# A change to a kernel

A Trainium2 kernel in raw Bass. Each change is traced through the code before it is run; then its result is given, and at the end why.

## The inputs

From the reference program:

~~~python
kernel_name = 'mk_adaln_attn_ffn_d1_seqx_r8_1b65b6'
~~~

The reference program's inputs, by name, type and shape:

~~~text
x: float32 [4, 256, 128]
cond_1024: float32 [4, 128]
L0_cond_w_q: float32 [128, 128]
L0_cond_b_q: float32 [128]
L0_cond_w_k: float32 [128, 128]
L0_cond_b_k: float32 [128]
L0_cond_w_v: float32 [128, 128]
L0_cond_b_v: float32 [128]
L0_cond_w_o: float32 [128, 128]
L0_cond_b_o: float32 [128]
L0_cond_w_f1: float32 [128, 512]
L0_cond_b_f1: float32 [512]
L0_cond_w_f2: float32 [512, 128]
L0_cond_b_f2: float32 [128]
L0_cond_w_ada: float32 [128, 768]
L0_cond_b_ada: float32 [768]
L0_attn_W_dq: float32 [128, 32]
L0_attn_W_uq: float32 [32, 128]
L0_attn_W_dkv: float32 [128, 32]
L0_attn_W_uk: float32 [32, 128]
L0_attn_W_uv: float32 [32, 128]
L0_attn_W_o: float32 [128, 128]
L0_cond2_Wx: float32 [128, 512]
L0_cond2_Wh: float32 [128, 512]
L0_cond2_b: float32 [512]
L0_ffn_w1: float32 [128, 512]
L0_ffn_b1: float32 [512]
L0_ffn_w2: float32 [512, 128]
L0_ffn_b2: float32 [128]
~~~

## The kernel

This version passes the check below. Parts that the changes do not touch are left out, as marked.

~~~python
import math
from contextlib import ExitStack
import concourse.bass as bass
from concourse import mybir
ALU = mybir.AluOpType
ACT = mybir.ActivationFunctionType
AX = mybir.AxisListType
F32 = mybir.dt.float32
F16 = mybir.dt.float16
BF16 = mybir.dt.bfloat16
B, S, D, H = 4, 256, 128, 16
HD = D // H
FF = 512
P = 128
HALVES = S // P
TILES = B * HALVES
GROUP = 4
NG = H // GROUP
FC = FF // P
VP = 32
LN_EXP = "natural_log_exp_and_others"
TANH_EXP = "exp_and_others"
EPS = 1e-7
MAX_TANH_ARG = 1.0 - 1e-5
CLIP = math.atanh(0.9999899864196777)
LN_EPS = 1e-6
TINY = EPS * EPS
SERIES_TO = 0.25
def _beta(a, b):
    return math.exp(math.lgamma(a) + math.lgamma(b) - math.lgamma(a + b))
HEADS_UP = _beta(HD / 2, 0.5) / _beta(D / 2, 0.5)
SCALE = 1.0 / math.sqrt(HD)
MASKED = -1e30
QK_SCALE = 1024.0
SLOTS = 4
STEPS = 32
CHUNKS = S // STEPS
GW = 4 * B
H_SCALE = 4096.0
W_SCALE = 16.0
A_SCALE = H_SCALE * W_SCALE
def adaln_attention_lstm_ffn(nc, x, cond, w_q, b_q, w_k, b_k, w_v, b_v, w_o, b_o, w_f1, b_f1, w_f2, b_f2,
                             w_ada, b_ada, W_dq, W_uq, W_dkv, W_uk, W_uv, W_o, Wx, Wh, b_g, w1, b1, w2, b2, out):
    with ExitStack() as ctx:
        def sb(name, shape, dt=F32):
            return ctx.enter_context(nc.sbuf_tensor(name, shape, dt))
        def ps(name, shape, dt=F32):
            return ctx.enter_context(nc.psum_tensor(name, shape, dt))
        def sem(name):
            return ctx.enter_context(nc.semaphore(name))
        ident = sb("ident", [P, P])
# ... lines 52 to 54 left out
        ones = sb("ones", [1, P])
# ... lines 56 to 69 left out
        bf2 = sb("bf2", [P, D])
        wd = sb("wd", [P, 2, 32])
        wu = sb("wu", [64, 2, D])
        wdT = sb("wdT", [64, P])
        w_mla = sb("w_mla", [P, 3, D])
        wo_m = sb("wo_m", [P, D])
        wx = sb("wx", [P, 4, D])
        wh = sb("wh", [P, 4, D])
        bg = sb("bg", [1, 4, D])
        wha = sb("wha", [P, 4, D], F16)
        whb = sb("whb", [P, 4, D], F16)
        w1s = sb("w1s", [P, FF])
        b1s = sb("b1s", [P, FC])
        w2s = sb("w2s", [P, FC, D])
        b2s = sb("b2s", [1, D])
        x_tb = sb("x_tb", [P, CHUNKS, D])
        x_tm = sb("x_tm", [P, TILES, D])
        ta = sb("ta", [P, TILES, D])
        tb = sb("tb", [P, TILES, D])
        v_tm = sb("v_tm", [P, TILES, D])
        x1_tm = sb("x1_tm", [P, TILES, D])
        o_tm = sb("o_tm", [P, TILES, D])
        vT = sb("vT", [P, TILES, P])
        q_tm = sb("q_tm", [P, 3, TILES, H, HD])
# ... lines 94 to 104 left out
        p_mla = sb("p_mla", [P, 2, 512])
# ... lines 106 to 114 left out
        hn_t = tb[:].rearrange("p t n -> p (t n)")[:, 512:512 + 3 * TILES * H]
        mx = sb("mx", [P, 2, GROUP])
        pt_mla = q_sq[:].rearrange("p a t h d -> p (a t h d)")[:, 1024:2048].rearrange("p (a n) -> p a n", a=2)
        gates = sb("gates", [P, 2, 5 * B])
        so = sb("so", [P, 2, B])
        pr = sb("pr", [P, 2, 2 * B])
        th = sb("th", [P, 2, B])
# ... lines 122 to 124 left out
        hist = v_tm[:].rearrange("p t n -> p (t n)").rearrange("p (t b) -> p t b", b=B)
        gel = ta[:].rearrange("p (a f) n -> p a f n", a=2)
        o_sb = tb[:, 0:2, :]
        x1T = vT[:].rearrange("p t n -> p (t n)")
        oT = qT[:].rearrange("p t n -> p (t n)")
        bank = ps("bank", [P, 8, 512])
        ld_x = sem("ld_x")
# ... lines 132 to 136 left out
        ld_xtb = sem("ld_xtb")
        consts = sem("consts")
# ... lines 139 to 183 left out
        f1_norm = sem("f1_norm")
# ... lines 185 to 190 left out
        co_ready = sem("co_ready")
# ... lines 192 to 200 left out
        mv_ready = sem("mv_ready")
# ... lines 202 to 209 left out
        mo_normed = sem("mo_normed")
        moT_mm = sem("moT_mm")
        moT_ready = sem("moT_ready")
        x1_mm = sem("x1_mm")
        x1_ready = sem("x1_ready")
        w_ready = sem("w_ready")
        h_ready = sem("h_ready")
        hb_ready = sem("hb_ready")
# ... lines 218 to 221 left out
        c_new = sem("c_new")
# ... lines 223 to 232 left out
        def doubled(a):
            return a.unsqueeze(2).to_broadcast([P, TILES * H, 2, HD])
# ... lines 235 to 237 left out
        def row(a):
            return a.rearrange("(a n) -> a n", a=1)
        def spread(a):
            return row(a).partition_broadcast(P).rearrange("p a n -> p (a n)") if len(row(a).partition_broadcast(P).shape) == 3 else row(a).partition_broadcast(P)
        def column(a, c):
            return a.rearrange("(c p) -> p c", c=c)
        def flat(a):
            return a.rearrange("p t n -> p (t n)")
        UNITS = [(0, g, b, 0) for g in range(NG) for b in range(B)]
        UNITS += [(1, g, b, i) for g in range(NG) for b in range(B) for i in range(2)]
        GROUPS = [(half, g, b) for half in range(HALVES) for g in range(NG) for b in range(B)]
        FIRST_UNITS = B * NG
        SECOND_UNITS = 2 * B * NG
        ADA_PARTS = ((0, 2 * D), (2 * D, 6 * D))
        INPUTS_AT = {STEPS - 4: (0, 3), STEPS - 3: (3, 6), STEPS - 2: (6, 8)}
        free_steps = [t for t in range(S) if t % STEPS not in INPUTS_AT]
        slot_of = {t: divmod(i, 3) for i, t in enumerate(free_steps)}
        NO_SLOT = (S, 0)
        TAIL_FROM = free_steps[3 * (SECOND_UNITS + 3) + 2]
        FFN_FROM = S // 2
        FFN_EVERY = 16
        def group_of(m):
            return m if m < FIRST_UNITS else FIRST_UNITS + (m - FIRST_UNITS) // 2
        def last_unit(g):
            return g if g < FIRST_UNITS else FIRST_UNITS + 2 * (g - FIRST_UNITS) + 1
        def blocks(m):
            half, g, b, i = UNITS[m]
            if half == 0:
                return [(GROUP * g + j, j, 0) for j in range(GROUP)]
            return [(GROUP * g + 2 * i + j, 2 * i + j, kc) for j in range(2) for kc in range(2)]
        def f1_slot(f, k):
            base = (q_tm if f < 3 else q_sq)
            v = base[:].rearrange("p a t h d -> p (a t h d)")
            o = (f % 3) * B * S + 512 * k + (FF if f == 3 else 0)
            return v[:, o:o + 512]
        def f1_tm(t):
            o = (t % 2) * (FF + B * S)
            return q_sq[:].rearrange("p a t h d -> p (a t h d)")[:, o:o + FF]
        @block.sync
        def _(sp):
            sp.dma_start(cond4[:], cond).then_inc(ld_ada, 16)
            sp.dma_start(ada_w[:], w_ada).then_inc(ld_ada, 16)
            sp.dma_start(ada_b[:], row(b_ada).partition_broadcast(B).rearrange("p a n -> p (a n)")).then_inc(ld_ada, 16)
            sp.dma_start(wqkv[:, 0, :], w_q).then_inc(ld_qkv, 16)
            sp.dma_start(wqkv[:, 1, :], w_k).then_inc(ld_qkv, 16)
            sp.dma_start(wqkv[:, 2, :], w_v).then_inc(ld_qkv, 16)
            sp.dma_start(bqkv[:, 0, :], spread(b_q)).then_inc(ld_qkv, 16)
            sp.dma_start(bqkv[:, 1, :], spread(b_k)).then_inc(ld_qkv, 16)
            sp.dma_start(bqkv[:, 2, :], spread(b_v)).then_inc(ld_qkv, 16)
            for k, (a, z) in enumerate(ADA_PARTS):
                sp.wait_ge(ada_rows, k + 1)
                for bb in range(B):
                    sp.dma_start(ada[:, bb].rearrange("p s d -> p (s d)")[:, a:z],
                                 ada4[bb:bb + 1, a:z].unsqueeze(1).to_broadcast([1, P, z - a])).then_inc(ada_ready[k], 16)
            sp.dma_start(wo_c[:], w_o).then_inc(ld_cff, 16)
            sp.dma_start(bo_c[:], spread(b_o)).then_inc(ld_cff, 16)
            sp.dma_start(wf1[:], w_f1).then_inc(ld_cff, 16)
            sp.dma_start(bf1_all[:], spread(b_f1)).then_inc(ld_cff, 16)
            sp.dma_start(bf1_col[:], column(b_f1, FC), allow_slow_non_contiguous=True).then_inc(ld_cff, 16)
            sp.dma_start(wf2[:], w_f2.rearrange("(c p) d -> p c d", p=P)).then_inc(ld_cff, 16)
            sp.dma_start(bf2[:], spread(b_f2)).then_inc(ld_cff, 16)
            sp.dma_start(wd[:, 0, :], W_dq).then_inc(ld_mla, 16)
            sp.dma_start(wd[:, 1, :], W_dkv).then_inc(ld_mla, 16)
            sp.dma_start(wu[0:32, 0, :], W_uq).then_inc(ld_mla, 16)
            sp.dma_start(wu[32:64, 0, :], W_uk).then_inc(ld_mla, 16)
            sp.dma_start(wu[32:64, 1, :], W_uv).then_inc(ld_mla, 16)
            sp.dma_start(wo_m[:], W_o).then_inc(ld_mla, 16)
            for w_s, w_d in ((wx, Wx), (wh, Wh)):
                src = w_d.rearrange("k (g n) -> k g n", g=4)
                sp.dma_start(w_s[:, 0, :], src[:, 2, :]).then_inc(ld_rnn, 16)
                sp.dma_start(w_s[:, 1:3, :], src[:, 0:2, :]).then_inc(ld_rnn, 16)
                sp.dma_start(w_s[:, 3, :], src[:, 3, :]).then_inc(ld_rnn, 16)
            bsrc = row(b_g).rearrange("a (g n) -> a g n", g=4)
            sp.dma_start(bg[:, 0, :], bsrc[:, 2, :]).then_inc(ld_rnn, 16)
            sp.dma_start(bg[:, 1:3, :], bsrc[:, 0:2, :]).then_inc(ld_rnn, 16)
            sp.dma_start(bg[:, 3, :], bsrc[:, 3, :]).then_inc(ld_rnn, 16)
            sp.dma_start(w1s[:], w1).then_inc(ld_rnn, 16)
            sp.dma_start(b1s[:], column(b1, FC), allow_slow_non_contiguous=True).then_inc(ld_rnn, 16)
            sp.dma_start(w2s[:], w2.rearrange("(c p) d -> p c d", p=P)).then_inc(ld_rnn, 16)
            sp.dma_start(b2s[:], row(b2)).then_inc(ld_rnn, 16)
            for bb in range(B):
                sp.dma_start(x_tb[bb:P:B, :, :], x_steps[bb]).then_inc(ld_xtb, 16)
            sp.wait_ge(zeros, 2)
            for g in range(NG):
                sp.wait_ge(qT_ready, g + 1)
                for j in range(GROUP):
                    rows = slice(SLOTS * HD * j, SLOTS * HD * (j + 1))
                    sp.dma_start(q_slab[rows, GROUP * g + j, :], qS[rows, g, :]).then_inc(slab_group[g], 16)
            sp.wait_ge(zeros, 3)
            sp.wait_ge(mq_ready, 2)
            for h in range(H):
                sp.dma_start(qz[h * HD:(h + 1) * HD, h, :], flat(qT[h * HD:(h + 1) * HD])).then_inc(qz_group[h // GROUP], 16)
            for c in range(CHUNKS):
                sp.wait_ge(y_ready, c + 1)
                sp.dma_start(out_steps[c], o_sb[:, c % 2, :]).then_inc(stored[c % 2], 16)
            for k in range(2):
                sp.wait_ge(stored[k], 8 * CHUNKS)
        @block.gpsimd
        def _(pool):
            nc.gpsimd.memset(ident[:], 0.0).then_inc(consts, 1)
            nc.gpsimd.memset(mask[:], 0.0).then_inc(consts, 1)
            nc.gpsimd.memset(ones[:], 1.0).then_inc(consts, 1)
            pool.wait_ge(consts, 3)
            nc.gpsimd.affine_select(out=ident[:], in_=ident[:], compare_op=ALU.not_equal, fill=1.0, base=0,
                                    pattern=[[-1, P]], channel_multiplier=1).then_inc(consts, 1)
            nc.gpsimd.affine_select(out=mask[:], in_=mask[:], compare_op=ALU.is_ge, fill=MASKED, base=0,
                                    pattern=[[0, GROUP], [-1, P]], channel_multiplier=1).then_inc(consts, 1)
            pool.wait_ge(consts, 5)
            nc.gpsimd.tensor_copy(identb[:], ident[:]).then_inc(consts, 1)
            nc.gpsimd.tensor_copy(identh[:], ident[:]).then_inc(consts, 1)
            nc.gpsimd.memset(vaug[:], 0.0).then_inc(vaug_zero, 1)
            pool.wait_ge(vaug_zero, 1)
            nc.gpsimd.memset(vaug[:, :, :, HD:HD + 1], HEADS_UP).then_inc(zeros, 1)
            nc.gpsimd.memset(q_slab, 0.0).then_inc(zeros, 1)
            pool.wait_ge(score_mm, 2 * B * NG)
            nc.gpsimd.memset(qz[:], 0.0).then_inc(zeros, 1)
            pool.wait_ge(w_ready, 7)
            nc.gpsimd.tensor_tensor(whb[:], wh[:], wha[:], ALU.subtract).then_inc(w_ready, 1)
        @block.scalar
        def _(act):
            act.dma_start(x_tm[:], x_tiles).then_inc(ld_x, 16)
            taken = [0, 0, 0]
            def col(k):
                return sm[:, k, :]
            def root(a, y):
                taken[0] += 1
                act.wait_ge(roots_in, taken[0])
                nc.scalar.activation(y, a, ACT.Ln).then_inc(act_ch, 1)
                taken[1] += 1
                act.wait_ge(act_ch, taken[1])
                nc.scalar.activation(y, y, ACT.Exp, scale=-0.5).then_inc(roots_out, 1)
            def squared(src):
                for k in range(2):
                    taken[2] += 1
                    act.wait_ge(sq_in, taken[2])
                    ts = slice(TILES // 2 * k, TILES // 2 * (k + 1))
                    nc.scalar.activation(flat(tb[:, ts]), flat(src[:, ts]), ACT.Square).then_inc(sq_out, 1)
            def front_roots(k):
                root(col(4), col(21))
                act.wait_ge(ratio_ready, k)
                nc.scalar.activation(col(7), col(4), ACT.Ln, bias=1.0)
                nc.scalar.activation(col(6), col(4), ACT.Ln, bias=1.0, scale=-1.0).then_inc(ln_ready, 1)
                root(col(4), col(21))
            def join_roots(k):
                squared(ta)
                root(col(23), col(11))
                squared(ta)
                root(col(23), col(15))
                nc.scalar.preload_act_table_set(TANH_EXP)
                act.wait_ge(tanh_in, k)
                nc.scalar.activation(col(14), col(12), ACT.Tanh).then_inc(tanh_out, 1)
# ... lines 389 to 415 left out
            for k in range(2):
                act.wait_ge(oT_mm, k + 1)
                nc.scalar.activation(vT[:, 4 * k:4 * k + 4, :].rearrange("p t n -> p (t n)"), bank[:, k, :], ACT.Copy).then_inc(oT_ready, 1)
            join_roots(1)
            act.wait_ge(wd_turned, 1)
            nc.scalar.activation(wdT[:], bank[0:64, 4, 0:P], ACT.Copy).then_inc(wdT_ready, 1)
            act.wait_ge(w_mla_mm, 1)
            nc.scalar.activation(w_mla[:, 0, :], bank[:, 5, 0:D], ACT.Copy).then_inc(w_mla_ready, 1)
            nc.scalar.activation(w_mla[:, 1:3, :].rearrange("p a n -> p (a n)"), bank[:, 6, D:3 * D], ACT.Copy).then_inc(w_mla_ready, 1)
            act.wait_ge(ld_rnn, 16 * 13)
            for w in (wx, bg):
                for g0, g1, f in ((0, 3, .5), (3, 4, 1.)):
                    nc.scalar.mul(w[:, g0:g1, :], w[:, g0:g1, :], A_SCALE * f).then_inc(w_ready, 1)
            for g0, g1, f in ((0, 3, .5), (3, 4, 1.)):
                nc.scalar.mul(wh[:, g0:g1, :], wh[:, g0:g1, :], W_SCALE * f).then_inc(w_ready, 1)
            act.wait_ge(w_ready, 6)
            nc.scalar.activation(wha[:].rearrange("p g n -> p (g n)"), wh[:].rearrange("p g n -> p (g n)"), ACT.Copy).then_inc(w_ready, 1)
            nc.scalar.mul(h0[:], condT[:], H_SCALE).then_inc(w_ready, 1)
            nc.scalar.preload_act_table_set(LN_EXP)
            front_roots(2)
            squared(v_tm)
            root(col(23), col(10))
            for k in range(2):
                act.wait_ge(v_turned, 3 + k)
                nc.scalar.activation(vT[:, 4 * k:4 * k + 4, :].rearrange("p t n -> p (t n)"), bank[:, k, :], ACT.Copy).then_inc(vT_ready, 1)
            for t in range(TILES):
                act.wait_ge(f1_biased, t + 1)
                nc.scalar.activation(f1_tm(t), f1_tm(t), ACT.Square, accum_out=sm[:, 20, t:t + 1]).then_inc(f1_norm, 1)
            root(col(23), col(20))
            join_roots(2)
            for k in range(2):
                act.wait_ge(co_turned, k + 1)
                nc.scalar.activation(vT[:, 4 * k:4 * k + 4, :].rearrange("p t n -> p (t n)"), bank[:, k, :], ACT.Copy).then_inc(co_ready, 1)
            for k in range(2):
                act.wait_ge(mq_mm, k + 1)
                nc.scalar.mul(flat(qT[:, 4 * k:4 * k + 4, :]), bank[:, 2 + k, :], SCALE).then_inc(mq_ready, 1)
            def m_exp(m):
                act.wait_ge(mx_ready, m + 1)
                if m >= 2:
                    act.wait_ge(mt_mm, m - 1)
                n = P * (UNITS[m][0] + 1)
                for j in range(512 // n):
                    ins = nc.scalar.activation(p_mla[:, m % 2, j * n:(j + 1) * n], bank[:, m % 2, j * n:(j + 1) * n],
                                               ACT.Exp, bias=mx[:, m % 2, j:j + 1])
                ins.then_inc(mp_ready, 1)
            for m in range(FIRST_UNITS):
                m_exp(m)
            def gelu(c):
                act.wait_ge(ff_mm, c + 1)
                if c >= 2:
                    act.wait_ge(y_mm, c - 1)
                for f in range(FC):
                    ins = nc.scalar.activation(gel[:, c % 2, f, :], bank[:, c % 2, f * P:(f + 1) * P], ACT.Gelu,
                                               scale=1.0 / H_SCALE, bias=b1s[:, f:f + 1])
                ins.then_inc(gel_ready, 1)
            def act_jobs(t):
                m, w = slot_of.get(t, NO_SLOT)
                if w == 0 and 1 <= m <= SECOND_UNITS:
                    yield lambda: m_exp(FIRST_UNITS + m - 1)
                if t >= FFN_FROM and (t - FFN_FROM) % FFN_EVERY == 3 and (t - FFN_FROM) // FFN_EVERY < CHUNKS - 1:
                    yield lambda: gelu((t - FFN_FROM) // FFN_EVERY)
            for t in range(S):
                k = t % 2
                src = bank[:, 6 + (t // STEPS) % 2, (t % STEPS) * GW:(t % STEPS + 1) * GW]
                if t == 0:
                    act.wait_ge(c_new, 1)
                act.wait_ge(gates_mm, t + 1)
                nc.scalar.activation(gates[:, k, 0:GW], src, ACT.Tanh, scale=1.0 / A_SCALE).then_inc(gates_act, 1)
# ... lines 484 to 489 left out
        def _(vec):
            counts = {}
            def go(ins, signal=None):
                s = dve if signal is None else signal
                ins.then_inc(s, 1)
                counts[id(s)] = counts.get(id(s), 0) + 1
                return s
            def done(s=dve):
                vec.wait_ge(s, counts[id(s)])
            def step(ins, signal=None):
                done(go(ins, signal))
            V = nc.vector
            def wide(a):
                return a.unsqueeze(2).to_broadcast([P, TILES, D])
            def statistics(src):
                for t in range(TILES):
                    go(V.bn_stats(st6[:, t, :], src[:, t, :]))
                done()
                for t in range(TILES):
                    go(V.bn_aggr(mv[:, t, :], st6[:, t, :]))
                done()
# ... lines 511 to 520 left out
            def col(k):
                return sm[:, k, :]
            def rsqrt(a, y, t):
                vec.wait_ge(roots_out, counts[id(roots_in)])
                step(V.tensor_tensor(t, y, y, ALU.mult))
                step(V.scalar_tensor_tensor(t, t, -0.5, a, ALU.mult, ALU.mult))
                step(V.scalar_tensor_tensor(y, t, 1.5, y, ALU.add, ALU.mult))
            def half(a, k):
                n = a.shape[1] // 2
                return a[:, n * k:n * (k + 1)]
            def norms(dst):
                for k in range(2):
                    vec.wait_ge(sq_out, counts[id(sq_in)] - 1 + k)
                    go(V.tensor_reduce(half(dst, k), half(tb, k), AX.X, ALU.add))
                done()
# ... lines 536 to 538 left out
                def scaled(tiles):
                    for t in tiles:
                        go(V.scalar_tensor_tensor(ta[:, t, :], src[:, t, :], mv[:, t, 0:1], ada[:, t // HALVES, part + 1, :], ALU.subtract, ALU.mult))
# ... lines 542 to 613 left out
            def head_sums(t):
                vec.wait_ge(squares, t + 1)
                go(V.tensor_reduce(hn[:, :, t, :], q_sq[:, :, t], AX.X, ALU.add))
# ... lines 617 to 650 left out
            def o_copy(u):
                vec.wait_ge(pv_mm, u + 1)
                if u >= 2:
                    vec.wait_ge(o_turned, u - 1)
                V.tensor_copy(oTs[:, u % 2, :], bank[:, 4 + u % 2, 0:S]).then_inc(o_copied, 1)
            def o_norm(u):
                vec.wait_ge(o_turned, u + 1)
                g, bb = divmod(u, B)
                tr = bank[:, 6 + u % 2, 0:S].rearrange("p (h j v) -> p h j v", h=HALVES, j=GROUP)
                step(V.reciprocal(rd[:, u % 2], tr[:, :, :, HD]))
                o4 = o_tm[:].rearrange("p t (g j d) -> p t g j d", g=NG, d=HD)
                V.tensor_tensor(o4[:, HALVES * bb:HALVES * bb + HALVES, g], tr[:, :, :, 0:HD],
                                rd[:, u % 2].unsqueeze(3).to_broadcast([P, HALVES, GROUP, HD]), ALU.mult).then_inc(o_normed, 1)
# ... lines 664 to 702 left out
            for k in range(2):
                vec.wait_ge(mv_mm, k + 1)
                V.tensor_copy(vaug[:, 4 * k:4 * k + 4, :, 0:HD], bank[:, 6 + k, :].rearrange("p (t h d) -> p t h d", t=4, h=H)).then_inc(mv_ready, 1)
            def m_max(m):
                half = UNITS[m][0]
                n = P * (half + 1)
                vec.wait_ge(ms_mm, m + 1)
                if m >= 2:
                    vec.wait_ge(mp_ready, m - 1)
                V.tensor_reduce(mx[:, m % 2, 0:512 // n], bank[:, m % 2, :].rearrange("p (j n) -> p j n", n=n), AX.X, ALU.max,
                                negate=True).then_inc(mx_ready, 1)
            def m_weights(m):
                vec.wait_ge(mt_mm, m + 1)
                if m >= 2:
                    vec.wait_ge(mpv_mm, m - 1)
                V.tensor_copy(pt_mla[:, m % 2, :], bank[:, 2 + m % 2, :]).then_inc(mt_ready, 1)
            def m_out(g):
                vec.wait_ge(mpv_mm, last_unit(g) + 1)
                if g >= 2:
                    vec.wait_ge(mo_turned, g - 1)
                V.tensor_copy(oTs[:, g % 2, 0:P], bank[:, 4, 0:P]).then_inc(mo_copied, 1)
            def m_norm(g):
                half, hg, b = GROUPS[g]
                vec.wait_ge(mo_turned, g + 1)
                tr = bank[:, 5, 0:P].rearrange("p (j v) -> p j v", j=GROUP)
                step(V.reciprocal(rdm[:, g % 2], tr[:, :, HD]))
                o4 = o_tm[:].rearrange("p t (g j d) -> p t g j d", g=NG, d=HD)
                V.tensor_tensor(o4[:, HALVES * b + half, hg], tr[:, :, 0:HD],
                                rdm[:, g % 2].unsqueeze(2).to_broadcast([P, GROUP, HD]), ALU.mult).then_inc(mo_normed, 1)
            def m_oT(half):
                vec.wait_ge(moT_mm, half + 1)
                V.tensor_copy(oT[:, half * 512:half * 512 + 512].rearrange("p (t b) -> p t b", b=B),
                              bank[:, 0, :].rearrange("p (b t) -> p t b", b=B)).then_inc(moT_ready, 1)
            def m_x1(half):
                vec.wait_ge(x1_mm, half + 1)
                V.tensor_copy(x1T[:, half * 512:half * 512 + 512], bank[:, 1, :]).then_inc(x1_ready, 1)
            m_max(0)
            for m in range(FIRST_UNITS):
                if m + 1 < FIRST_UNITS:
# ... lines 742 to 747 left out
            m_out(FIRST_UNITS - 1)
            m_norm(FIRST_UNITS - 2)
            m_norm(FIRST_UNITS - 1)
            m_oT(0)
            m_x1(0)
            step(V.memset(gates[:], 0.0), c_new)
            def result(c):
                vec.wait_ge(y_mm, c + 1)
                vec.wait_ge(ld_xtb, 64)
                if c >= 2:
                    vec.wait_ge(stored[c % 2], 16 * (c // 2))
                V.tensor_tensor(o_sb[:, c % 2, :], bank[:, 2 + c % 2, 0:D], x_tb[:, c, :], ALU.add).then_inc(y_ready, 1)
            def vec_jobs(t):
                m, w = slot_of.get(t, NO_SLOT)
# ... lines 762 to 768 left out
                    yield lambda: m_norm(FIRST_UNITS + (m - 5) // 2)
                if t == TAIL_FROM + 1:
                    yield lambda: m_oT(1)
                if t == TAIL_FROM + 6:
                    yield lambda: m_x1(1)
                if t >= FFN_FROM and (t - FFN_FROM) % FFN_EVERY == 12 and (t - FFN_FROM) // FFN_EVERY < CHUNKS - 1:
                    yield lambda: result((t - FFN_FROM) // FFN_EVERY)
            for t in range(S):
                k = t % 2
                vec.wait_ge(gates_act, t + 1)
                V.scalar_tensor_tensor(pr[:, k, :], gates[:, k, B:3 * B], 1.0, gates[:, k, 3 * B:5 * B], ALU.add, ALU.mult).then_inc(p_ready, 1)
                V.tensor_scalar(so[:, k, :], gates[:, k, 0:B], 1.0, 0.5 * H_SCALE, ALU.add, ALU.mult).then_inc(so_ready, 1)
                vec.wait_ge(p_ready, t + 1)
                V.scalar_tensor_tensor(gates[:, 1 - k, 4 * B:5 * B], pr[:, k, B:2 * B], 0.5, pr[:, k, 0:B], ALU.mult, ALU.add).then_inc(c_new, 1)
                vec.wait_ge(th_act, t + 1)
                V.tensor_tensor(ha[:, k, :], so[:, k, :], th[:, k, :], ALU.mult).then_inc(h_ready, 1)
                hs = hist[:, t, :]
                V.tensor_tensor(hs, so[:, k, :], th[:, k, :], ALU.mult).then_inc(hist_ready, 1)
                vec.wait_ge(hist_ready, t + 1)
                V.tensor_tensor(hb[:, k, :], hs, ha[:, k, :], ALU.subtract).then_inc(hb_ready, 1)
                for job in vec_jobs(t):
                    job()
            result(CHUNKS - 1)
        @block.tensor
        def _(pe):
            T = nc.tensor
            pe.wait_ge(consts, 7)
            pe.wait_ge(ld_ada, 48)
            T.transpose(bank[:, 0, 0:B], cond4[:], ident[0:B, 0:B]).then_inc(cond_t, 1)
            pe.wait_ge(cond_ready, 1)
            for k, (a, z) in enumerate(ADA_PARTS):
                T.matmul(bank[0:B, 1 + k, 0:z - a], condT[:], ada_w[:, a:z], start=True, stop=True).then_inc(ada_mm, 1)
            def turn8(src, base, signal, ready=None, count=0):
                for k in range(2):
                    if ready is not None:
                        pe.wait_ge(ready, count + k + 1)
                    for t in range(4):
                        ins = T.transpose(bank[:, base + k, t * P:(t + 1) * P], src(4 * k + t), ident[:])
                    ins.then_inc(signal, 1)
# ... lines 808 to 810 left out
            for t in range(TILES):
                pe.wait_ge(vT_ready, 1 + t // 4)
                if t >= 4:
                    pe.wait_ge(qkv_ready, t - 3)
                T.matmul(bank[:, 2 + t % 4, 0:3 * D], vT[:, t, :], wqkv[:].rearrange("p a n -> p (a n)"), start=True, stop=True).then_inc(qkv_mm, 1)
            for pair, low, base, signal in ((q_pair, q_low, NG, q_turned), (k_pair, k_low, 0, k_turned)):
                pe.wait_ge(low, 1)
# ... lines 818 to 836 left out
            def values(u, kc):
                g, bb = divmod(u, B)
                if kc == 0:
                    pe.wait_ge(exp_done, 2 * u + 2)
                    if u >= 2:
                        pe.wait_ge(o_copied, u - 1)
                for j in range(GROUP):
                    ins = T.matmul(bank[VP * j:VP * j + VP, 4 + u % 2, 0:S], vaug[:, HALVES * bb + kc, GROUP * g + j, :],
                                   p_cond[(2 * u + j // 2) % 6][:, (2 * kc + j % 2) * S:(2 * kc + j % 2 + 1) * S],
                                   start=(kc == 0), stop=(kc == 1), tile_position=(0, VP * j))
                if kc == 1:
                    ins.then_inc(pv_mm, 1)
            def o_turn(u):
                pe.wait_ge(o_copied, u + 1)
                if u >= 2:
                    pe.wait_ge(o_normed, u - 1)
                for half in range(HALVES):
                    ins = T.transpose(bank[:, 6 + u % 2, half * P:(half + 1) * P], oTs[:, u % 2, half * P:(half + 1) * P], ident[:])
                ins.then_inc(o_turned, 1)
            pe.wait_ge(kT_ready, 2)
            pe.wait_ge(vaug_ready, 1)
            N = 2 * B * NG
# ... lines 859 to 875 left out
            pe.wait_ge(ld_mla, 16 * 6)
            T.transpose(bank[0:64, 4, 0:P], wd[:].rearrange("p a n -> p (a n)"), ident[:]).then_inc(wd_turned, 1)
            pe.wait_ge(wdT_ready, 1)
            for i, (rows, w) in enumerate(((slice(0, 32), wu[0:32, 0, :]), (slice(32, 64), wu[32:64, 0, :]), (slice(32, 64), wu[32:64, 1, :]))):
# ... lines 880 to 883 left out
            for f in range(FC):
                for k in range(2):
# ... lines 886 to 888 left out
                    T.matmul(bank[:, 2 + i % 2, :], wf1[:, f * P:(f + 1) * P], vT[:, 4 * k:4 * k + 4, :].rearrange("p t n -> p (t n)"),
                             start=True, stop=True).then_inc(f1_mm, 1)
                    t = i
                    if t >= 2:
                        pe.wait_ge(f1_biased, t - 1)
                    T.matmul(bank[:, 4 + t % 2, :], vT[:, t, :], wf1[:], start=True, stop=True).then_inc(f1n_mm, 1)
            pe.wait_ge(f1_ready, 2 * FC)
            for t in range(TILES):
                for f in range(FC):
                    ins = T.matmul(bank[:, 6 + t // 4, (t % 4) * P:(t % 4 + 1) * P], f1_slot(f, t // 4)[:, (t % 4) * P:(t % 4 + 1) * P],
                                   wf2[:, f, :], start=(f == 0), stop=(f == FC - 1))
            ins.then_inc(f2_mm, 1)
            pe.wait_ge(cond_out, 1)
            turn8(lambda t: v_tm[:, t, :], 0, co_turned)
            pe.wait_ge(w_mla_ready, 2)
            for j, signal in ((0, mq_mm), (1, mk_mm)):
                for k in range(2):
                    pe.wait_ge(co_ready, k + 1)
                    T.matmul(bank[:, 2 + 2 * j + k, :], w_mla[:, j, :], flat(vT[:, 4 * k:4 * k + 4, :]), start=True, stop=True).then_inc(signal, 1)
            for k in range(2):
                for t in range(4):
# ... lines 910 to 912 left out
            def m_scores(m, part=None):
                half, g, b, i = UNITS[m]
                n = P * (half + 1)
                per = 512 // n
                if part in (None, 0) and m >= 2:
                    pe.wait_ge(mp_ready, m - 1)
                js = range(per) if part is None else [part]
                for j in js:
                    h = GROUP * g + 2 * i + j
                    T.matmul(bank[:, m % 2, j * n:(j + 1) * n], qz[:, h, b * S + half * P:b * S + half * P + P],
                             kT_flat[:, b * S:b * S + n], start=(j == 0), stop=True, skip_group_check=True)
                    if half == 1:
                        ins = T.matmul(bank[:, m % 2, (j + 1) * n - P:(j + 1) * n], identb[:], mask[:, 0, :], start=False, stop=True,
                                       skip_group_check=True)
                if half == 0:
                    ins = T.matmul(bank[:, m % 2, :], identb[:], mask[:], start=False, stop=True, skip_group_check=True)
                if js[-1] == per - 1:
                    ins.then_inc(ms_mm, 1)
            def m_turn(m, blocks=range(4)):
                if blocks[0] == 0:
                    pe.wait_ge(mp_ready, m + 1)
                    if m >= 2:
                        pe.wait_ge(mt_ready, m - 1)
                for i in blocks:
                    ins = T.transpose(bank[:, 2 + m % 2, i * P:(i + 1) * P], p_mla[:, m % 2, i * P:(i + 1) * P], ident[:])
                if blocks[-1] == 3:
                    ins.then_inc(mt_mm, 1)
            def m_values(m, parts=range(4)):
                half, _, b, _ = UNITS[m]
                g = group_of(m)
                if parts[0] == 0:
                    pe.wait_ge(mt_ready, m + 1)
                    if g >= 1:
                        pe.wait_ge(mo_copied, g)
                for i in parts:
                    h, j, kc = blocks(m)[i]
                    ins = T.matmul(bank[VP * j:VP * j + VP, 4, 0:P], vaug[:, HALVES * b + kc, h, :], pt_mla[:, m % 2, i * P:(i + 1) * P],
                                   start=(kc == 0), stop=(kc == half), tile_position=(0, VP * j))
                if parts[-1] == 3:
                    ins.then_inc(mpv_mm, 1)
            def m_back(g):
                pe.wait_ge(mo_copied, g + 1)
                if g >= 1:
                    pe.wait_ge(mo_normed, g)
                T.transpose(bank[:, 5, 0:P], oTs[:, g % 2, 0:P], ident[:]).then_inc(mo_turned, 1)
            def m_turn_out(half):
                pe.wait_ge(mo_normed, (half + 1) * FIRST_UNITS)
                for b in range(B):
                    ins = T.transpose(bank[:, 0, b * P:(b + 1) * P], o_tm[:, HALVES * b + half, :], ident[:])
                ins.then_inc(moT_mm, 1)
            def m_x1(half, c):
                if c == 0:
                    pe.wait_ge(moT_ready, half + 1)
                i = half * 4 + c
                T.matmul(bank[:, 1, c * P:(c + 1) * P], wo_m[:], oT[:, i * P:(i + 1) * P], start=True, stop=False)
                ins = T.matmul(bank[:, 1, c * P:(c + 1) * P], x_tb[:, i, :], ident[:], start=False, stop=True)
                if c == 3:
                    ins.then_inc(x1_mm, 1)
            pe.wait_ge(mk_ready, 2)
            pe.wait_ge(qz_group[0], 16 * GROUP)
            m_scores(0)
# ... lines 974 to 983 left out
            m_values(FIRST_UNITS - 1)
            m_back(FIRST_UNITS - 2)
            m_back(FIRST_UNITS - 1)
            pe.wait_ge(ld_xtb, 64)
            m_turn_out(0)
            for c in range(4):
                m_x1(0, c)
            pe.wait_ge(x1_ready, 1)
            pe.wait_ge(w_ready, 9)
            def inputs_of(c, parts=range(8)):
                acc = bank[:, 6 + c % 2, :].rearrange("p (t g b) -> p t g b", g=4, b=B)
                if parts[0] == 0 and c == 4:
                    pe.wait_ge(x1_ready, 2)
                for i in parts:
                    g = i // 2
                    if i % 2 == 0:
                        T.matmul(acc[:, :, g, :], bg[:, g, :], ones[:].rearrange("a (t b) -> a t b", b=B), start=(g == 0), stop=True,
                                 skip_group_check=True)
                    else:
                        T.matmul(acc[:, :, g, :], wx[:, g, :], x1T[:, c * P:(c + 1) * P], start=False, stop=True, skip_group_check=True)
            def ffn_up(c, fs=range(FC)):
                pe.wait_ge(hist_ready, STEPS * (c + 1))
                if c >= 2:
                    pe.wait_ge(gel_ready, c - 1)
                for f in fs:
                    ins = T.matmul(bank[:, c % 2, f * P:(f + 1) * P], w1s[:, f * P:(f + 1) * P],
                                   hist[:, c * STEPS:(c + 1) * STEPS, :].rearrange("p t b -> p (t b)"), start=True, stop=True)
                if fs[-1] == FC - 1:
                    ins.then_inc(ff_mm, 1)
            def ffn_down(c, part=(0, 1, 2)):
                pe.wait_ge(gel_ready, c + 1)
                if c >= 2:
                    pe.wait_ge(y_ready, c - 1)
                y = bank[:, 2 + c % 2, 0:D]
                if 0 in part:
                    T.matmul(y, ones[:], b2s[:], start=True, stop=False)
                    T.matmul(y, oT[:, c * P:(c + 1) * P], wo_m[:], start=False, stop=False)
                for f in (f for p in part if p for f in (2 * p - 2, 2 * p - 1)):
                    ins = T.matmul(y, gel[:, c % 2, f, :], w2s[:, f, :], start=False, stop=(f == FC - 1))
                if 2 in part:
                    ins.then_inc(y_mm, 1)
            inputs_of(0)
            def pe_jobs(t):
                m, w = slot_of.get(t, NO_SLOT)
                if w == 0 and 3 <= m <= SECOND_UNITS + 2:
                    yield lambda: m_values(FIRST_UNITS + m - 3, range(3, 4))
                if w == 0 and m < SECOND_UNITS:
                    yield lambda: m_scores(FIRST_UNITS + m, 0)
                if w == 0 and m >= 5 and m % 2 == 1 and m <= SECOND_UNITS + 3:
                    yield lambda: m_back(FIRST_UNITS + (m - 5) // 2)
                if w == 1 and m < SECOND_UNITS:
                    yield lambda: m_scores(FIRST_UNITS + m, 1)
                if w == 1 and 1 <= m <= SECOND_UNITS:
                    yield lambda: m_turn(FIRST_UNITS + m - 1, range(0, 1))
                if w == 2 and 1 <= m <= SECOND_UNITS:
                    yield lambda: m_turn(FIRST_UNITS + m - 1, range(1, 4))
                if w == 2 and 2 <= m <= SECOND_UNITS + 1:
                    yield lambda: m_values(FIRST_UNITS + m - 2, range(0, 3))
                if t == TAIL_FROM:
                    yield lambda: m_turn_out(1)
                if TAIL_FROM + 2 <= t < TAIL_FROM + 6:
                    yield lambda: m_x1(1, t - TAIL_FROM - 2)
                if t % STEPS in INPUTS_AT and t < S - STEPS:
                    yield lambda: inputs_of(t // STEPS + 1, range(*INPUTS_AT[t % STEPS]))
                if t >= FFN_FROM and (t - FFN_FROM) // FFN_EVERY < CHUNKS - 1:
                    c, i = divmod(t - FFN_FROM, FFN_EVERY)
                    if i in (0, 2):
                        yield lambda: ffn_up(c, range(i, i + 2))
                    if i in (5, 7, 9):
                        yield lambda: ffn_down(c, ((i - 5) // 2,))
# ... lines 1054 to 1058 left out
                def add(w, h):
                    for g in range(4):
                        ins = T.matmul(acc[:, g * B:(g + 1) * B], w[:, g, :], h, start=False, stop=True, skip_group_check=True)
                    return ins
# ... lines 1063 to 1073 left out
_INS = ['x', 'cond_1024', 'L0_cond_w_q', 'L0_cond_b_q', 'L0_cond_w_k', 'L0_cond_b_k', 'L0_cond_w_v', 'L0_cond_b_v',
# ... lines 1075 to 1077 left out
def kernel(**inputs):
# ... lines 1079 to 1083 left out
    for name in _INS:
        a = np.ascontiguousarray(inputs[name])
        arrays[f"in_{name}"] = a
        args.append(nc.dram_tensor(f"in_{name}", a.shape, mybir.dt.from_np(a.dtype), kind="ExternalInput").ap())
    args.append(nc.dram_tensor("out_y", (B, S, D), F32, kind="ExternalOutput").ap())
# ... lines 1089 to 1092 left out
~~~

## The check

Each version is built for the chip and then run in the instruction-level simulator with its race detector on. The run must end, and the outputs must be finite and agree with the reference within bounds. A version can fail by a data race, a semaphore race, a deadlock, NaN or inf, wrong values, a read of memory that it has not written, or a refusal by the build. The simulator fills memory that was never written with NaN and refuses most reads of bytes that still belong to an earlier tile.

## Change 1, to the kernel above

~~~diff
--- before.py
+++ after.py
@@ -39,6 +39,8 @@
 H_SCALE = 4096.0
 W_SCALE = 16.0
 A_SCALE = H_SCALE * W_SCALE
+BF16_PARTS = 3
+BIAS_ROWS = BF16_PARTS * 4
 def adaln_attention_lstm_ffn(nc, x, cond, w_q, b_q, w_k, b_k, w_v, b_v, w_o, b_o, w_f1, b_f1, w_f2, b_f2,
                              w_ada, b_ada, W_dq, W_uq, W_dkv, W_uk, W_uv, W_o, Wx, Wh, b_g, w1, b1, w2, b2, out):
     with ExitStack() as ctx:
@@ -70,12 +72,14 @@
         bf2 = sb("bf2", [P, D])
         wd = sb("wd", [P, 2, 32])
         wu = sb("wu", [64, 2, D])
-        wdT = sb("wdT", [64, P])
         w_mla = sb("w_mla", [P, 3, D])
         wo_m = sb("wo_m", [P, D])
         wx = sb("wx", [P, 4, D])
         wh = sb("wh", [P, 4, D])
         bg = sb("bg", [1, 4, D])
+        bg_rows = sb("bg_rows", [BIAS_ROWS, D], BF16)
+        gate_cols = sb("gate_cols", [BIAS_ROWS, STEPS * GW], BF16)
+        wox = sb("wox", [P, 4, D])
         wha = sb("wha", [P, 4, D], F16)
         whb = sb("whb", [P, 4, D], F16)
         w1s = sb("w1s", [P, FF])
@@ -115,6 +119,10 @@
         hn_t = tb[:].rearrange("p t n -> p (t n)")[:, 512:512 + 3 * TILES * H]
         mx = sb("mx", [P, 2, GROUP])
         pt_mla = q_sq[:].rearrange("p a t h d -> p (a t h d)")[:, 1024:2048].rearrange("p (a n) -> p a n", a=2)
+        q_tm_flat = q_tm[:].rearrange("p a t h d -> p (a t h d)")
+        wdT = q_tm_flat[0:64, 0:P]
+        woT = ta[:, 0, :]
+        bg_parts = p_mla[0:1].rearrange("p a n -> p (a n)").bitcast(BF16)[:, 0:BIAS_ROWS * D].rearrange("p (r n) -> p r n", n=D)
         gates = sb("gates", [P, 2, 5 * B])
         so = sb("so", [P, 2, B])
         pr = sb("pr", [P, 2, 2 * B])
@@ -125,7 +133,7 @@
         hist = v_tm[:].rearrange("p t n -> p (t n)").rearrange("p (t b) -> p t b", b=B)
         gel = ta[:].rearrange("p (a f) n -> p a f n", a=2)
         o_sb = tb[:, 0:2, :]
-        x1T = vT[:].rearrange("p t n -> p (t n)")
+        xT = x1_tm[:].rearrange("p t n -> p (t n)")
         oT = qT[:].rearrange("p t n -> p (t n)")
         bank = ps("bank", [P, 8, 512])
         ld_x = sem("ld_x")
@@ -210,8 +218,14 @@
         mo_normed = sem("mo_normed")
         moT_mm = sem("moT_mm")
         moT_ready = sem("moT_ready")
-        x1_mm = sem("x1_mm")
-        x1_ready = sem("x1_ready")
+        bias_part = sem("bias_part")
+        bias_ready = sem("bias_ready")
+        wo_turned = sem("wo_turned")
+        woT_ready = sem("woT_ready")
+        wox_mm = sem("wox_mm")
+        wox_ready = sem("wox_ready")
+        x_turned = sem("x_turned")
+        xT_ready = sem("xT_ready")
         w_ready = sem("w_ready")
         h_ready = sem("h_ready")
         hb_ready = sem("hb_ready")
@@ -249,7 +263,7 @@
         FIRST_UNITS = B * NG
         SECOND_UNITS = 2 * B * NG
         ADA_PARTS = ((0, 2 * D), (2 * D, 6 * D))
-        INPUTS_AT = {STEPS - 4: (0, 3), STEPS - 3: (3, 6), STEPS - 2: (6, 8)}
+        INPUTS_AT = {STEPS - 4: (0, 3), STEPS - 3: (3, 6), STEPS - 2: (6, 9)}
         free_steps = [t for t in range(S) if t % STEPS not in INPUTS_AT]
         slot_of = {t: divmod(i, 3) for i, t in enumerate(free_steps)}
         NO_SLOT = (S, 0)
@@ -323,6 +337,8 @@
                 for j in range(GROUP):
                     rows = slice(SLOTS * HD * j, SLOTS * HD * (j + 1))
                     sp.dma_start(q_slab[rows, GROUP * g + j, :], qS[rows, g, :]).then_inc(slab_group[g], 16)
+            sp.wait_ge(bias_part, 2 * BF16_PARTS - 1)
+            sp.dma_start(bg_rows[:].unsqueeze(0), bg_parts).then_inc(bias_ready, 16)
             sp.wait_ge(zeros, 3)
             sp.wait_ge(mq_ready, 2)
             for h in range(H):
@@ -336,13 +352,16 @@
         def _(pool):
             nc.gpsimd.memset(ident[:], 0.0).then_inc(consts, 1)
             nc.gpsimd.memset(mask[:], 0.0).then_inc(consts, 1)
-            nc.gpsimd.memset(ones[:], 1.0).then_inc(consts, 1)
+            nc.gpsimd.memset(gate_cols[:], 0.0).then_inc(consts, 1)
             pool.wait_ge(consts, 3)
             nc.gpsimd.affine_select(out=ident[:], in_=ident[:], compare_op=ALU.not_equal, fill=1.0, base=0,
                                     pattern=[[-1, P]], channel_multiplier=1).then_inc(consts, 1)
             nc.gpsimd.affine_select(out=mask[:], in_=mask[:], compare_op=ALU.is_ge, fill=MASKED, base=0,
                                     pattern=[[0, GROUP], [-1, P]], channel_multiplier=1).then_inc(consts, 1)
-            pool.wait_ge(consts, 5)
+            for i in range(BF16_PARTS):
+                nc.gpsimd.affine_select(out=gate_cols[:], in_=gate_cols[:], compare_op=ALU.not_equal, fill=1.0, base=-4 * i,
+                                        pattern=[[0, STEPS], [-1, 4], [0, B]], channel_multiplier=1).then_inc(consts, 1)
+                pool.wait_ge(consts, 6 + i)
             nc.gpsimd.tensor_copy(identb[:], ident[:]).then_inc(consts, 1)
             nc.gpsimd.tensor_copy(identh[:], ident[:]).then_inc(consts, 1)
             nc.gpsimd.memset(vaug[:], 0.0).then_inc(vaug_zero, 1)
@@ -351,6 +370,15 @@
             nc.gpsimd.memset(q_slab, 0.0).then_inc(zeros, 1)
             pool.wait_ge(score_mm, 2 * B * NG)
             nc.gpsimd.memset(qz[:], 0.0).then_inc(zeros, 1)
+            pool.wait_ge(w_ready, 4)
+            bias = bg[:].rearrange("a g n -> a (g n)")
+            for i in range(BF16_PARTS):
+                part = bg_parts[:, 4 * i:4 * i + 4, :].rearrange("a g n -> a (g n)")
+                nc.gpsimd.tensor_copy(part, bias).then_inc(bias_part, 1)
+                pool.wait_ge(bias_part, 2 * i + 1)
+                if i < BF16_PARTS - 1:
+                    nc.gpsimd.tensor_tensor(bias, bias, part, ALU.subtract).then_inc(bias_part, 1)
+                    pool.wait_ge(bias_part, 2 * i + 2)
             pool.wait_ge(w_ready, 7)
             nc.gpsimd.tensor_tensor(whb[:], wh[:], wha[:], ALU.subtract).then_inc(w_ready, 1)
         @block.scalar
@@ -443,12 +471,19 @@
                 nc.scalar.activation(f1_tm(t), f1_tm(t), ACT.Square, accum_out=sm[:, 20, t:t + 1]).then_inc(f1_norm, 1)
             root(col(23), col(20))
             join_roots(2)
+            act.wait_ge(wo_turned, 1)
+            nc.scalar.activation(woT, bank[:, 4, 0:P], ACT.Copy).then_inc(woT_ready, 1)
+            act.wait_ge(wox_mm, 1)
+            nc.scalar.activation(wox[:].rearrange("p g n -> p (g n)"), bank[:, 5, :], ACT.Copy).then_inc(wox_ready, 1)
             for k in range(2):
                 act.wait_ge(co_turned, k + 1)
                 nc.scalar.activation(vT[:, 4 * k:4 * k + 4, :].rearrange("p t n -> p (t n)"), bank[:, k, :], ACT.Copy).then_inc(co_ready, 1)
             for k in range(2):
                 act.wait_ge(mq_mm, k + 1)
                 nc.scalar.mul(flat(qT[:, 4 * k:4 * k + 4, :]), bank[:, 2 + k, :], SCALE).then_inc(mq_ready, 1)
+            for k in range(2):
+                act.wait_ge(x_turned, k + 1)
+                nc.scalar.activation(xT[:, 512 * k:512 * k + 512], bank[:, k, :], ACT.Copy).then_inc(xT_ready, 1)
             def m_exp(m):
                 act.wait_ge(mx_ready, m + 1)
                 if m >= 2:
@@ -731,11 +766,9 @@
                                 rdm[:, g % 2].unsqueeze(2).to_broadcast([P, GROUP, HD]), ALU.mult).then_inc(mo_normed, 1)
             def m_oT(half):
                 vec.wait_ge(moT_mm, half + 1)
-                V.tensor_copy(oT[:, half * 512:half * 512 + 512].rearrange("p (t b) -> p t b", b=B),
-                              bank[:, 0, :].rearrange("p (b t) -> p t b", b=B)).then_inc(moT_ready, 1)
-            def m_x1(half):
-                vec.wait_ge(x1_mm, half + 1)
-                V.tensor_copy(x1T[:, half * 512:half * 512 + 512], bank[:, 1, :]).then_inc(x1_ready, 1)
+                for a, z in ((0, STEPS), (STEPS, P)):
+                    V.tensor_copy(oT[:, half * 512 + a * B:half * 512 + z * B].rearrange("p (t b) -> p t b", b=B),
+                                  bank[:, 0, :].rearrange("p (b t) -> p t b", b=B)[:, a:z, :]).then_inc(moT_ready, 1)
             m_max(0)
             for m in range(FIRST_UNITS):
                 if m + 1 < FIRST_UNITS:
@@ -748,9 +781,8 @@
             m_out(FIRST_UNITS - 1)
             m_norm(FIRST_UNITS - 2)
             m_norm(FIRST_UNITS - 1)
+            step(V.memset(gates[:], 0.0), c_new)
             m_oT(0)
-            m_x1(0)
-            step(V.memset(gates[:], 0.0), c_new)
             def result(c):
                 vec.wait_ge(y_mm, c + 1)
                 vec.wait_ge(ld_xtb, 64)
@@ -769,8 +801,6 @@
                     yield lambda: m_norm(FIRST_UNITS + (m - 5) // 2)
                 if t == TAIL_FROM + 1:
                     yield lambda: m_oT(1)
-                if t == TAIL_FROM + 6:
-                    yield lambda: m_x1(1)
                 if t >= FFN_FROM and (t - FFN_FROM) % FFN_EVERY == 12 and (t - FFN_FROM) // FFN_EVERY < CHUNKS - 1:
                     yield lambda: result((t - FFN_FROM) // FFN_EVERY)
             for t in range(S):
@@ -792,7 +822,7 @@
         @block.tensor
         def _(pe):
             T = nc.tensor
-            pe.wait_ge(consts, 7)
+            pe.wait_ge(consts, 10)
             pe.wait_ge(ld_ada, 48)
             T.transpose(bank[:, 0, 0:B], cond4[:], ident[0:B, 0:B]).then_inc(cond_t, 1)
             pe.wait_ge(cond_ready, 1)
@@ -898,6 +928,10 @@
                     ins = T.matmul(bank[:, 6 + t // 4, (t % 4) * P:(t % 4 + 1) * P], f1_slot(f, t // 4)[:, (t % 4) * P:(t % 4 + 1) * P],
                                    wf2[:, f, :], start=(f == 0), stop=(f == FC - 1))
             ins.then_inc(f2_mm, 1)
+            pe.wait_ge(f1_norm, TILES)
+            T.transpose(bank[:, 4, 0:P], wo_m[:], ident[:]).then_inc(wo_turned, 1)
+            pe.wait_ge(woT_ready, 1)
+            T.matmul(bank[:, 5, :], woT, wx[:].rearrange("p g n -> p (g n)"), start=True, stop=True).then_inc(wox_mm, 1)
             pe.wait_ge(cond_out, 1)
             turn8(lambda t: v_tm[:, t, :], 0, co_turned)
             pe.wait_ge(w_mla_ready, 2)
@@ -960,14 +994,29 @@
                 for b in range(B):
                     ins = T.transpose(bank[:, 0, b * P:(b + 1) * P], o_tm[:, HALVES * b + half, :], ident[:])
                 ins.then_inc(moT_mm, 1)
-            def m_x1(half, c):
-                if c == 0:
-                    pe.wait_ge(moT_ready, half + 1)
-                i = half * 4 + c
-                T.matmul(bank[:, 1, c * P:(c + 1) * P], wo_m[:], oT[:, i * P:(i + 1) * P], start=True, stop=False)
-                ins = T.matmul(bank[:, 1, c * P:(c + 1) * P], x_tb[:, i, :], ident[:], start=False, stop=True)
-                if c == 3:
-                    ins.then_inc(x1_mm, 1)
+            def inputs_of(c, parts):
+                acc = bank[:, 6 + c % 2, :]
+                by_gate = acc.rearrange("p (t g b) -> p t g b", g=4, b=B)
+                cols = slice(c * P, (c + 1) * P)
+                for i in parts:
+                    if i == 0:
+                        T.matmul(acc, bg_rows[:], gate_cols[:], start=True, stop=True, skip_group_check=True)
+                    elif i <= 4:
+                        T.matmul(by_gate[:, :, i - 1, :], wx[:, i - 1, :], xT[:, cols], start=False, stop=True, skip_group_check=True)
+                    else:
+                        if i == 5 and c in (0, 1, 4):
+                            pe.wait_ge(moT_ready, (1, 2, None, None, 4)[c])
+                        T.matmul(by_gate[:, :, i - 5, :], wox[:, i - 5, :], oT[:, cols], start=False, stop=True, skip_group_check=True)
+            pe.wait_ge(ld_xtb, 64)
+            for k in range(2):
+                pe.wait_ge(co_ready, k + 1)
+                for t in range(4):
+                    ins = T.transpose(bank[:, k, t * P:(t + 1) * P], x_tb[:, 4 * k + t, :], ident[:])
+                ins.then_inc(x_turned, 1)
+            pe.wait_ge(mv_ready, 1)
+            pe.wait_ge(bias_ready, 16)
+            pe.wait_ge(xT_ready, 2)
+            inputs_of(0, range(0, 5))
             pe.wait_ge(mk_ready, 2)
             pe.wait_ge(qz_group[0], 16 * GROUP)
             m_scores(0)
@@ -984,23 +1033,9 @@
             m_values(FIRST_UNITS - 1)
             m_back(FIRST_UNITS - 2)
             m_back(FIRST_UNITS - 1)
-            pe.wait_ge(ld_xtb, 64)
             m_turn_out(0)
-            for c in range(4):
-                m_x1(0, c)
-            pe.wait_ge(x1_ready, 1)
+            inputs_of(0, range(5, 9))
             pe.wait_ge(w_ready, 9)
-            def inputs_of(c, parts=range(8)):
-                acc = bank[:, 6 + c % 2, :].rearrange("p (t g b) -> p t g b", g=4, b=B)
-                if parts[0] == 0 and c == 4:
-                    pe.wait_ge(x1_ready, 2)
-                for i in parts:
-                    g = i // 2
-                    if i % 2 == 0:
-                        T.matmul(acc[:, :, g, :], bg[:, g, :], ones[:].rearrange("a (t b) -> a t b", b=B), start=(g == 0), stop=True,
-                                 skip_group_check=True)
-                    else:
-                        T.matmul(acc[:, :, g, :], wx[:, g, :], x1T[:, c * P:(c + 1) * P], start=False, stop=True, skip_group_check=True)
             def ffn_up(c, fs=range(FC)):
                 pe.wait_ge(hist_ready, STEPS * (c + 1))
                 if c >= 2:
@@ -1022,7 +1057,6 @@
                     ins = T.matmul(y, gel[:, c % 2, f, :], w2s[:, f, :], start=False, stop=(f == FC - 1))
                 if 2 in part:
                     ins.then_inc(y_mm, 1)
-            inputs_of(0)
             def pe_jobs(t):
                 m, w = slot_of.get(t, NO_SLOT)
                 if w == 0 and 3 <= m <= SECOND_UNITS + 2:
@@ -1041,8 +1075,6 @@
                     yield lambda: m_values(FIRST_UNITS + m - 2, range(0, 3))
                 if t == TAIL_FROM:
                     yield lambda: m_turn_out(1)
-                if TAIL_FROM + 2 <= t < TAIL_FROM + 6:
-                    yield lambda: m_x1(1, t - TAIL_FROM - 2)
                 if t % STEPS in INPUTS_AT and t < S - STEPS:
                     yield lambda: inputs_of(t // STEPS + 1, range(*INPUTS_AT[t % STEPS]))
                 if t >= FFN_FROM and (t - FFN_FROM) // FFN_EVERY < CHUNKS - 1:
~~~

### Trace

1. Hunks in diff order.
   - Constants `BF16_PARTS = 3` and `BIAS_ROWS = 12` are added.
   - SBUF: `wdT` becomes a view of `q_tm`. `bg_rows`, `gate_cols` and `wox` are new. `woT` is a view of `ta[:, 0, :]`, `bg_parts` a bf16 view of `p_mla` partition 0, and `xT` a view of `x1_tm` that replaces `x1T`.
   - Semaphores `x1_mm` and `x1_ready` go; eight new ones come.
   - `INPUTS_AT` now covers 9 parts.
   - Sync: one DMA, `bg_parts` to `bg_rows`.
   - Pool: the `ones` memset becomes a `gate_cols` memset; three selects and the bias split are added.
   - Scalar: copies to `woT` (bank 4), `wox` (bank 5) and `xT` (banks 0, 1).
   - Vector: `m_oT` is split into two copies of bank 0; `m_x1` is removed; the `gates` memset moves ahead of `m_oT(0)`.
   - Tensor: `consts` wait is 10, the `wox` product is added, `inputs_of` is rewritten, and `m_x1` and its waits are removed.

2. Do the `consts` counts agree? Three memsets give 3, and the ident and mask selects give 5. The loop gives 6, 7, 8, with waits at 6, 7, 8. `identb` and `identh` give 10, and `pe.wait_ge(consts, 10)` matches. `-4i + p - g` is zero at row `4i+g`, so each of the 12 rows marks one gate's columns, 32*4 = 128 of the 512. The values are right.

3. Is the bias split ordered? `pool.wait_ge(w_ready, 4)` follows the two `wx` and two `bg` scalings. Copies and subtractions each wait for the previous one: `bias_part` runs 1, 2, 3, 4, 5. Sync waits for `2 * 3 - 1 = 5`. The view takes 12*128 = 1536 of the 2048 bf16 elements. PE waits `bias_ready, 16` before `m_scores(0)`, so `m_exp(0)`, which overwrites `p_mla`, comes after the DMA. This closes.

4. Is the algebra of `wox` right? The transpose gives `woT`, and the matmul gives `woT.T @ wx = wo_m @ wx`. As lhsT against `oT` that is `wx.T @ (wo_m.T @ oT)`, the old product without the intermediate. `wx` is already scaled, since the scalar copy chain lies after those `mul` calls.

5. Banks 4 and 5 around `wox`: PE waits `f1_norm, TILES`, and each `f1_norm` follows an `f1_biased`, so both banks are drained. The later `mk_mm` matmuls write banks 4 and 5 after `co_ready`, which scalar raises after the `wox` copy. ScalarE is a strict FIFO, and the `woT` copy's own semaphore and `co_ready` gate PE. Closed.

6. Does `woT` in `ta[:, 0, :]` meet a late reader of `ta`? Scalar writes it after `join_roots(2)` and `wo_turned`, and PE raises `wo_turned` before `pe.wait_ge(cond_out, 1)`. If the vector join reads `ta` after `tanh_out`, nothing orders that read. The join lines are left out, so this stays open and carries no verdict.

7. `xT` in `x1_tm`: the `x_turned` transposes write banks 0 and 1 after `co_ready` 1 and 2. `cond_out` precedes that, so the join is over. `pe.wait_ge(xT_ready, 2)` precedes both the first use and `m_scores(0)` into bank 0. `inputs_of(0, range(0, 5))` writes bank 6 after `mv_ready, 1`, which drains it. `start=True` only in part 0 clears the bank once; the rest accumulate. Closed.

8. Who writes `ones`? The only printed writer was `nc.gpsimd.memset(ones[:], 1.0)`, now replaced. `ffn_down` still issues `T.matmul(y, ones[:], b2s[:], start=True, stop=False)`. Unless an unseen line writes it, the operand is NaN fill. Its first read is at `FFN_FROM + 5 = 133`, when `i == 5` gives part 0. That is a real fault, but late in the run.

9. The removed block carried `pe.wait_ge(x1_ready, 1)`. Vector raised `x1_ready` after `m_oT(0)`, so it ordered the whole read of bank 0 before the recurrence. What replaces it? `inputs_of(0, range(5, 9))` waits `moT_ready` at `(1, 2, None, None, 4)[0] = 1`. The first piece of `m_oT(0)` covers t in 0..31 of bank 0 and raises 1. The second covers 32..127 of each b and raises 2.

10. What does PE write next in bank 0? After four matmuls into bank 6 and `pe.wait_ge(w_ready, 9)`, the loop reaches t = 0. `slot_of[0] = (0, 0)`, so `pe_jobs(0)` yields `m_scores(16, 0)`. It waits `mp_ready, 15`, already met since all 16 first units are done. It writes `bank[:, 0, 0:256]` with `start=True`.
    The second copy reads `bank[:, 0, :]` viewed as (b t), t 32..127, which includes columns 32..127 and 160..255. The bytes overlap.

11. Could another edge order them? `w_ready` comes from scalar and pool. `mp_ready` comes from scalar. The first recurrent input is `h0`, also under `w_ready`. Scalar's `c_new, 1` is now met before `m_oT(0)`, because the memset was moved ahead of it, so gate work no longer implies the copy either. The first wait at `moT_ready` 2 is `inputs_of(1)` part 5 at t = 29. The frame of the PE loop is partly left out, but no t = 0 result from vector is needed by step 0's gates. The Trainium skill's PSUM page asks for a guard by bank and quadrant, and names a TensorE write beside a VectorE read there as a collision.

12. Second half: `m_turn_out(1)` is at `free_steps[107] = 116`, and `m_oT(1)` at 117. `ffn_up(0)` writes bank 0 at 128 after `hist_ready, 128`. Vector raises the 128th at t = 127, past both copies. `inputs_of(4)` waits 4. That side is ordered.

13. Ranking: the bank 0 overlap at t = 0 comes first. The unwritten `ones` follows at t = 133 and would show as a read of memory that it has not written if the race were not reported. The `ta` question is unproved. The forecast is a data race between the second `m_oT(0)` copy and `m_scores(16, 0)`, with the read of the unwritten `ones` as the runner-up.

Verdict before the run: it fails with a data race (chance of passing: 3 in 100).

### Result

The version was refused by the build.

~~~text
ValueError: I-123: neuron-cc cannot compile the DMA traced at kernel.py:341. Its destination access pattern on bg_rows is [[1, 1], [96, 16], [1, 96]] ([step, count] in elements, after Bass reshaped it to match the other side), starting at element 0. Dim 0 has a step of 1, but dim 0 on SB visits partitions, which are 128 elements apart in this tensor. To stay inside one partition, make that partition dim 0 with a count of 1 and put the steps in later dims, for example tile[p : p + 1, :].rearrange("o (a b) -> o a b", b=...). To visit several partitions, step a multiple of 128 elements, or issue one DMA for each step of dim 0.
  line 1122, in kernel: r = run_bass_kernel_spmd(nc, [arrays], core_ids=[0])
~~~

## Trying a fix

The message refuses line 341, the `bg_parts` to `bg_rows` DMA. `bg_parts` holds 12 * 128 = 1536 contiguous elements on partition 0. To match it, `bg_rows[:].unsqueeze(0)` became [[1, 1], [96, 16], [1, 96]], whose dim 0 steps 1 where a partition step is 128; 96-element pieces fit no 128-element row. The trace missed this. A repair needs one DMA per destination row, as the message offers, and `bias_ready` at 16 * 12. No other printed DMA has this slip. The refusal preceded the run, so steps 8 to 11 still stand: `ones` needs its memset, and `m_scores(16, 0)` needs `moT_ready` 2. Step 6's open read of `ta` likely follows `tanh_out`; waiting for `cond_out` before writing `woT` closes it.

~~~diff
--- before.py
+++ after.py
@@ -339,5 +339,6 @@
                     sp.dma_start(q_slab[rows, GROUP * g + j, :], qS[rows, g, :]).then_inc(slab_group[g], 16)
             sp.wait_ge(bias_part, 2 * BF16_PARTS - 1)
-            sp.dma_start(bg_rows[:].unsqueeze(0), bg_parts).then_inc(bias_ready, 16)
+            for r in range(BIAS_ROWS):
+                sp.dma_start(bg_rows[r:r + 1, :], bg_parts[:, r, :]).then_inc(bias_ready, 16)
             sp.wait_ge(zeros, 3)
             sp.wait_ge(mq_ready, 2)
@@ -365,4 +366,5 @@
             nc.gpsimd.tensor_copy(identb[:], ident[:]).then_inc(consts, 1)
             nc.gpsimd.tensor_copy(identh[:], ident[:]).then_inc(consts, 1)
+            nc.gpsimd.memset(ones[:], 1.0).then_inc(consts, 1)
             nc.gpsimd.memset(vaug[:], 0.0).then_inc(vaug_zero, 1)
             pool.wait_ge(vaug_zero, 1)
@@ -473,4 +475,5 @@
             join_roots(2)
             act.wait_ge(wo_turned, 1)
+            act.wait_ge(cond_out, 1)
             nc.scalar.activation(woT, bank[:, 4, 0:P], ACT.Copy).then_inc(woT_ready, 1)
             act.wait_ge(wox_mm, 1)
@@ -823,5 +826,5 @@
         def _(pe):
             T = nc.tensor
-            pe.wait_ge(consts, 10)
+            pe.wait_ge(consts, 11)
             pe.wait_ge(ld_ada, 48)
             T.transpose(bank[:, 0, 0:B], cond4[:], ident[0:B, 0:B]).then_inc(cond_t, 1)
@@ -951,4 +954,6 @@
                 if part in (None, 0) and m >= 2:
                     pe.wait_ge(mp_ready, m - 1)
+                if m == FIRST_UNITS and part == 0:
+                    pe.wait_ge(moT_ready, 2)
                 js = range(per) if part is None else [part]
                 for j in js:
@@ -1015,5 +1020,5 @@
                 ins.then_inc(x_turned, 1)
             pe.wait_ge(mv_ready, 1)
-            pe.wait_ge(bias_ready, 16)
+            pe.wait_ge(bias_ready, 16 * BIAS_ROWS)
             pe.wait_ge(xT_ready, 2)
             inputs_of(0, range(0, 5))
~~~

Each DMA now names one partition and 128 contiguous elements on both sides, and 12 of them raise `bias_ready` to 192. `consts` reaches 11 with `ones`. `moT_ready` 2 comes from vector work that needs nothing from step 0, and `cond_out` should need nothing from scalar after `join_roots(2)`, so neither wait should deadlock. The remaining risk is an earlier user of `p_mla`, `q_tm` or `x1_tm` in the left-out lines, which could show as a race. Chance of passing: 72 in 100.

The patched version passed the check.

The run confirms that one DMA per row, with the count of 192, cures the refusal; a chip run was not made. "96-element pieces fit no 128-element row" is false: the first piece fits in row 0, but 96 does not divide 128. "A repair needs one DMA per destination row" is too strong: the message also allows a dim 0 that steps a multiple of 128 elements. The `ones` memset and both added waits were not tested alone, and the `cond_out` wait guesses at left-out lines. The `moT_ready` wait keeps `m_scores(16, 0)` from writing bank 0 until the second copy has read it.

## Why change 1 failed

The deciding rule is that an SBUF operand takes its partitions from dim 0 alone; the Trainium skill's SBUF and DMA pages state it. `unsqueeze(0)` moved the rows of `bg_rows` to dim 1, where steps no longer select partitions. Before the change `bg` lay on one partition and fed the matmul directly, so no DMA had to spread it over rows.

On a chip. The build refuses this version, so no program exists and nothing reaches a chip.

The trace in hindsight. Step 3 went wrong. It counted `bias_part`, the elements and the wait of 5, then wrote "This closes" without forming the access pattern of `bg_rows[:].unsqueeze(0)`. The declaration `[BIAS_ROWS, D]` and the `unsqueeze(0)` show the partition dim pushed to dim 1 before any run.

Step 12 also misread a wait. `ffn_up(0)` waits `hist_ready` at `STEPS * (c + 1)`, which is 32 for c = 0, not 128. Vector raises the 32nd at t = 31, long before `m_oT(1)`, so that wait does not order the copies of `m_oT(1)` before the write to bank 0. The order comes from the other wait that step 12 names: part 5 of `inputs_of(4)`, at t = 125, waits `moT_ready` 4, which the second copy of `m_oT(1)` raises, and PE reaches `ffn_up(0)` only at t = 128. So the conclusion of step 12 holds.

The other counts hold: `consts` reaching 10, t = 29, 116 and 133, and the 2048-element view.

Steps 8 and 9 to 11 name further faults that the refused build never reached. No printed line of the failing version writes `ones`, though `ffn_down` reads it. The second `m_oT(0)` copy reads bank 0 with no printed wait before `m_scores(16, 0)` writes it. Step 6 left the `ta` overlap unproved. The patched version guards all three at once, so its pass does not show which of them would have failed alone.

Step 13 ranked a simulator race first, but a refusal by the build comes before any race.

To carry over. When a change adds or reshapes an SBUF operand, write out its [step, count] pattern and check that dim 0 carries the partitions and that every later dim stays inside one partition's row, above all after `unsqueeze(0)`.
